# A change to a kernel

A Trainium2 kernel in raw Bass. Each change is traced through the code before it is run; then its result is given, and at the end why.

## The kernel

This version passes the check below. Parts that the changes do not touch are left out, as marked.

~~~python
from contextlib import ExitStack
import numpy as np
import concourse.bass as bass
from concourse import mybir
from concourse.alu_op_type import AluOpType as ALU
F32 = mybir.dt.float32
BF16 = mybir.dt.bfloat16
I32 = mybir.dt.int32
U8 = mybir.dt.uint8
ACT = mybir.ActivationFunctionType
AX_X = mybir.AxisListType.X
LN2 = float(np.log(2.0))
P = 128
PAIR = 2 * P
QUAD = 2 * PAIR
W = 64
RING = 4
# ... lines 18 to 24 stand in the diff
def steps(eng, first, last, peel, unroll, body, tail=0):
    start = first + peel
    assert start % unroll == 0
    stop = start + max(0, (last - tail - start) // unroll * unroll)
    for i in range(first, min(start, last)):
        body(i, i % unroll)
    if stop > start:
        with eng.Fori(start, stop - unroll + 1, unroll) as base:
            for u in range(unroll):
                body(base + u, u)
    for i in range(stop, last):
        body(i, i % unroll)
def per_ring(i, u, ring, count):
    if isinstance(i, int):
        return count * (i // ring + 1)
    return (i - u + ring) * (count // ring)
def gnn_layer(nc, x, src, dst, edge_attr, dist, We1, be1, We2, be2, Wn1, bn1, Wn2, bn2,
              Ws1, bs1, Ws2, bs2, out):
    N, D = x.shape
    E = src.shape[0]
    F = 2 * D
    assert D == 64 and F == P and N > P
    PB = 125
    GN = 4 * PB
    NG = N // GN
    NB = 4 * NG
    assert NG * GN == N
    NS = 5
    GS = NG // NS
    assert NS * GS == NG
    SB = -(-N // P)
    SB += SB % 2
    NQ = -(-E // QUAD)
    FULL = E // QUAD
    REM = E - FULL * QUAD
    REMP = REM - PAIR
    assert FULL == NQ - 1 and REMP > 0 and PAIR % REMP == 0 and REMP % 64 == 0
    NT = 4 * NQ
    RG = -(-NQ // P)
    RL = NQ - (RG - 1) * P
    assert RG > 1 and RL > 1
    STEPS = 8
    NODE0 = 206
    BACK = 4
    EARLY = NG - 3
    TAIL0 = NODE0 + STEPS * EARLY
    assert NODE0 % 2 == 0 and EARLY % 2 == 0 and TAIL0 + STEPS < NQ < TAIL0 + STEPS + 3
    def group_at(s):
        return EARLY + (s - TAIL0) // STEPS, (s - TAIL0) % STEPS
    def rows_of(g):
        return P if g < RG - 1 else RL
    with ExitStack() as ctx:
        ctx.enter_context(nc.allow_non_contiguous_dma(reason="small tables"))
        def sb(name, shape, dt=F32):
            return ctx.enter_context(nc.sbuf_tensor(name, shape, dt))
        def sem(name):
            return ctx.enter_context(nc.semaphore(name))
        rel_tab = nc.dram_tensor("rel_tab", (2, RG * P, PAIR), U8, kind="Internal").ap()
        b_tab = nc.dram_tensor("b_tab", (N, F), F32, kind="Internal").ap()
        w_tab = nc.dram_tensor("w_tab", (1, RG * P * 2), I32, kind="Internal").ap()
        ident = sb("ident", [P, P])
# ... lines 86 to 88 left out
        iota_p = sb("iota_p", [P, 1])
# ... lines 90 to 111 left out
        brow1 = sb("brow1", [P, QUAD], BF16)
        brow2 = sb("brow2", [P, QUAD], BF16)
        biasb = sb("biasb", [P, QUAD], BF16)
        rows_i = sb("rows_i", [P, 2, RG, QUAD], I32)
        rows_d = sb("rows_d", [P, RG, QUAD])
        rel_u8 = sb("rel_u8", [P, RG, QUAD], U8)
# ... lines 118 to 122 left out
        w_all = sb("w_all", [1, NQ * 2], I32)
        srcT = sb("srcT", [P, NT], I32)
        relT = sb("relT", [P, NT])
        cutT = sb("cutT", [P, NT])
        spanmax = sb("spanmax", [P, 1])
        flagf = sb("flagf", [1, 2])
        flag_i = sb("flag_i", [1, 2], I32)
        acc = sb("acc", [P, SB * P])
        xs = sb("xs", [P, NB, D])
# ... lines 132 to 141 stand in the diff
        lg = sb("lg", [P, 2, QUAD + PAIR])
        hid = sb("hid", [P, 2, QUAD + PAIR])
        gcut = sb("gcut", [P, 2, PAIR])
        msg = sb("msg", [P, 2, 4, D])
        rows_f = [rows_i[:, 0].bitcast(F32), rows_i[:, 1].bitcast(F32), rows_d]
# ... lines 147 to 153 stand in the diff
        lgn = sb("lgn", [P, 2 * PB])
        reln = sb("reln", [P, 2 * PB])
        hidn = sb("hidn", [P, 2 * PB])
        sq = sb("sq", [P, 4, D])
        svar, veps, lvar, rstd, rsq, rcor = (sb(n, [P, 4]) for n in ("svar", "veps", "lvar", "rstd", "rsq", "rcor"))
        ps = ctx.enter_context(nc.psum_tensor("ps", [P, 8, 512], F32))
        ps_xe, ps_s = ps[:, 4, :], ps[:, 7, :]
# ... lines 161 to 163 left out
        ps_iota = ps_s[:, 3 * P:3 * P + W]
        ps_h = ps[:, 0:2, 3 * P:3 * P + PB]
        ps_y = ps[0:PB, 2:4, 3 * P:4 * P]
        ld_src = [sem(f"ld_src{k}") for k in range(2)]
        ld_x = [sem(f"ld_x{k}") for k in range(NS)]
        ld_dst, ld_dist, ld_wn, ld_w, ld_bd, ld_b = (sem(n) for n in (
            "ld_dst", "ld_dist", "ld_wn", "ld_w", "ld_bd", "ld_b"))
        zeroed, rows_filled, consts, iotas, iota_f, dve_chain = (sem(n) for n in (
            "zeroed", "rows_filled", "consts", "iotas", "iota_f", "dve_chain"))
        src_rows, rel_rows, row_t, row_e = (sem(n) for n in ("src_rows", "rel_rows", "row_t", "row_e"))
        rel_ready, rel_stored, rel_begun, w_ready, w_stored, w_loaded = (sem(n) for n in (
            "rel_ready", "rel_stored", "rel_begun", "w_ready", "w_stored", "w_loaded"))
        span_ready, span_t, flag_ready = sem("span_ready"), sem("span_t"), sem("flag_ready")
# ... lines 177 to 186 stand in the diff
        g_wbc, g_dst, g_idx, g_begun, g_a, g_rel, g_src = (sem(n) for n in (
            "g_wbc", "g_dst", "g_idx", "g_begun", "g_a", "g_rel", "g_src"))
        g_oh, g_mm, g_add = ([sem(f"{n}{k}") for k in range(2)] for n in ("g_oh", "g_mm", "g_add"))
        x_sum, x_two, xc_ready = sem("x_sum"), sem("x_two"), sem("xc_ready")
        h_mm, h_abs, h_relu, h_exp, h_ln, h_b, y_mm, y_add, y_sq, y_sum, y_out, s_out = (sem(n) for n in (
            "h_mm", "h_abs", "h_relu", "h_exp", "h_ln", "h_b", "y_mm", "y_add", "y_sq", "y_sum", "y_out", "s_out"))
        v_eps, v_ln, r_exp, r_sq, r_cor, r_ready = (sem(n) for n in ("v_eps", "v_ln", "r_exp", "r_sq", "r_cor", "r_ready"))
# ... lines 194 to 204 left out
        def _(sp):
            def load_tail(t, to, done):
                sp.dma_start(to[0:RL - 1, RG - 1, :],
                             t[(RG - 1) * P * QUAD:FULL * QUAD].rearrange("(r e) -> r e", e=QUAD)).then_inc(done, 16)
                sp.dma_start(to[RL - 1:RL, RG - 1, 0:PAIR],
                             t[FULL * QUAD:FULL * QUAD + PAIR].rearrange("(r e) -> r e", r=1)).then_inc(done, 16)
                sp.dma_start(to[RL - 1:RL, RG - 1, PAIR:QUAD].rearrange("r (k e) -> r k e", e=REMP),
                             t[FULL * QUAD + PAIR:E].rearrange("(r e) -> r e", r=1).unsqueeze(1).broadcast_to(
                                 [1, PAIR // REMP, REMP])).then_inc(done, 16)
            def head(t, g0, g1):
                return t[g0 * P * QUAD:g1 * P * QUAD].rearrange("(g p e) -> p g e", p=P, e=QUAD)
            ed = dist.rearrange("e a -> (e a)")
            sp.dma_start(rows_i[:, 0, 0:1, :], head(src, 0, 1)).then_inc(ld_src[0], 16)
# ... lines 218 to 245 stand in the diff
            def load_x(n):
                some = slice(GS * n, GS * (n + 1))
                sp.dma_start(xs[0:PB, :, :].rearrange("p (g b) d -> p g (b d)", b=4)[:, some, :],
# ... lines 249 to 255 stand in the diff
            sp.dma_start(rows_i[:, 0, 1:RG - 1, :], head(src, 1, RG - 1)).then_inc(ld_src[1], 16)
            load_tail(src, rows_i[:, 0], ld_src[1])
            for g in range(NG):
                sp.wait_ge(sh_act, g + 1)
                sp.wait_ge(sh_dve, g + 1)
                sp.dma_start(b_tab[g * GN:(g + 1) * GN, :].rearrange("(p b) f -> p (b f)", b=4),
                             share[0:PB, g % SHARES, :, :].rearrange("p b f -> p (b f)")).then_inc(sh_st[g % SHARES], 16)
            for k in range(SHARES):
                sp.wait_ge(sh_st[k], 16 * len(range(k, NG, SHARES)))
# ... lines 265 to 289 stand in the diff
                sp.dma_start(rows, xs[0:PB, bass.ds(g * 4, 4), :].rearrange("p b d -> p (b d)")).then_inc(s_out, 16)
            general = general_of(sp)
# ... lines 292 to 313 stand in the diff
        @block.gpsimd
        def _(pool):
            pool.memset(ident[:, :], 0.0).then_inc(consts, 1)
            pool.wait_ge(consts, 1)
            pool.affine_select(out=ident[:, :], in_=ident[:, :], compare_op=ALU.not_equal, fill=1.0,
                               base=0, pattern=[[-1, P]], channel_multiplier=1).then_inc(consts, 1)
            pool.iota(iota_i[:, :], pattern=[[1, P]], base=0, channel_multiplier=0).then_inc(iotas, 1)
            pool.iota(iota_pi[:, :], pattern=[[1, 1]], base=0, channel_multiplier=1).then_inc(iotas, 1)
            def gather_rows(to, idx, done):
                for t in range(4):
                    pool.indirect_dma_start(to[:, t % 2, t // 2, :], None, x,
                                            bass.IndirectOffsetOnAxis(ap=idx[:, t:t + 1], axis=0)).then_inc(done, 16)
            def fast_step(q):
                if q % P == 0:
                    pool.wait_ge(row_e, 1 if q == 0 else 2 * RG + q // P + 1)
                if q >= ARING:
                    pool.wait_ge(xe_t, q - (ARING - 1))
                gather_rows(ga[:, q % ARING], srcT[:, 4 * q:4 * q + 4], s_ga[q % ARING])
            def general_step(q, u):
                pool.wait_ge(g_idx, q * 32 + 32)
                if reached(q, 1):
                    pool.wait_ge(xe_t, q)
                pool.sem_inc(g_begun, 1)
                gather_rows(ga[:, 0], gen_idx[:, 0:4], g_a)
                gather_rows(ga[:, 1], gen_idx[:, 4:8], g_a)
            for q in range(ARING):
                fast_step(q)
            general = general_of(pool)
            with pool.If(general):
# ... lines 343 to 345 left out
                steps(pool, 0, NQ, RING, RING, general_step, tail=1)
            with pool.Else():
                for q in range(ARING, NQ):
                    fast_step(q)
        @block.tensor
        def _(pe):
            pe.wait_ge(consts, 2)
            def transpose_rows(k, g, n):
# ... lines 354 to 356 left out
                for t in range(4):
                    first = (t // 2) * PAIR + t % 2
                    mm = pe.transpose(ps[:, 6 + n % 2, t * P:t * P + rows],
                                      rows_f[k][0:rows, g, first:first + PAIR - 1:2], ident[0:rows, 0:rows])
                mm.then_inc(row_t, 1)
            def turn(g):
# ... lines 363 to 365 left out
                for h in range(2):
                    mm = pe.transpose(ps_t[g % 2][:, h * PB:(h + 1) * PB],
                                      xs[0:PB, 4 * g + 2 * h:4 * g + 2 * h + 2, :].rearrange("p c d -> p (c d)"),
                                      ident[0:PB, 0:PB])
# ... lines 370 to 384 left out
            pe.transpose(ps[0:1, 5, 0:P], spanmax[:, 0:1], ident[:, :]).then_inc(span_t, 1)
# ... lines 386 to 391 left out
            for g in range(NG):
                if g + 1 < NG:
# ... lines 394 to 405 left out
            pe.wait_ge(shifted, 1)
            pe.matmul(ps[:, 7, 0:D], shift[:, 0, :], wn2[:, :], start=True, stop=True)
            pe.matmul(ps[:, 7, D:2 * D], shift[0:D, 1, :], we2s[:, :], start=True, stop=True)
            pe.matmul(ps[:, 7, 2 * D:3 * D], shift[0:D, 2, :], ws2[0:D, :], start=True, stop=True).then_inc(bias_mm, 1)
            pe.wait_ge(bias_ready, 1)
            pe.wait_ge(ld_bd, 16 * 4)
            pe.wait_ge(sh_act, NG)
# ... lines 413 to 424 stand in the diff
                mm.then_inc(xe_t, 1)
            def gates_in(u, slot):
                for j in range(2):
                    half = slice(j * D, (j + 1) * D)
                    for k in range(2):
                        mm = pe.matmul(ps[k * D:(k + 1) * D, 2 * (u % 2) + j, PAIR:PAIR + P], we1[half, :],
                                       xe[half, slot, 0, k * P:(k + 1) * P], start=True, stop=True)
                return mm
            def front(q, v, node=None):
                u, b = v % RING, v % BRING
                pe.wait_ge(xe_e, q + 1)
# ... lines 436 to 442 stand in the diff
                        weights, rows = (wn1[half, 0, :], xe[half, u % 2, 1, :]) if end == 0 else (bw[half, b, :], ohT[half, u % 2, :])
                        pe.matmul(ps[:, 2 * (u % 2) + k, 0:PAIR], weights, rows,
                                  start=(end == 0), stop=(end == 1), skip_group_check=True)
                if node is not None:
                    node_step(q, *node)
                gates_in(u, u % 2).then_inc(z_mm, 1)
            def mid(q, u, hg, ring):
                pe.wait_ge(hid_b, q + 1)
                if reached(q, ring):
# ... lines 452 to 457 left out
                for j in range(2):
                    mm = pe.matmul(gates[:, :, j, :], hid[:, u % 2, QUAD + j * P:QUAD + (j + 1) * P],
# ... lines 460 to 462 left out
            def back(q, u):
                pe.wait_ge(oh_b, q + 1 if isinstance(q, int) and q == NQ - 1 else q + 2)
                pe.wait_ge(msg_b, q + 1)
                if reached(q, 1):
                    pe.wait_ge(flushed, q)
                for j in range(2):
                    for k in range(2):
                        mm = pe.matmul(ps_s[k * D:(k + 1) * D, 0:W], msg[:, u % 2, 2 * k + j, :],
                                       oh[:, u, 2 * k + j, :], start=(j == 0), stop=(j == 1))
                mm.then_inc(sc_mm, 1)
            def node_hidden(g):
                sums = acc[:, bass.ds(g * GN, GN)].rearrange("f (p b) -> f b p", b=4)
# ... lines 475 to 479 left out
            def node_out(g):
                pe.wait_ge(h_b, g + 1)
                if reached(g, 1):
# ... lines 483 to 493 left out
            def fast_step(s, v, node=None):
                known = isinstance(s, int)
                u = v % RING
                if known and s == 0:
                    transposes(0, 0)
                if not known or s < NQ:
                    front(s, v, node)
                if not known or s + 1 < NQ:
                    transposes(s + 1, (v + 1) % ARING)
                if not known or s >= 3:
# ... lines 504 to 516 stand in the diff
                                          ga[:, end, j, :, :].rearrange("p k d -> p (k d)"), ident[:, :])
                mm.then_inc(xe_t, 1)
                pe.wait_ge(xe_e, q + 1)
                if reached(q, 2):
                    pe.wait_ge(hid_b, q - 1)
                for end in range(2):
                    for k in range(2):
                        half = slice(k * D, (k + 1) * D)
                        pe.matmul(ps[:, 2 * (u % 2) + k, 0:PAIR], wn1[half, end, :], xe[half, end, 1, :],
                                  start=(end == 0), stop=(end == 1), skip_group_check=True)
                gates_in(u, 0).then_inc(z_mm, 1)
                mid(q, u, ps_hg[0], 1)
                with pe.Fori(0, SB // 2) as b:
                    for k in range(2):
                        pe.wait_ge(msg_b, q + 1)
                        pe.wait_ge(g_oh[k], q * (SB // 2) + b + 1)
                        pe.wait_ge(g_add[1 - k], q * (SB // 2) + b + 1)
                        for t in range(4):
                            mm = pe.matmul(ps_s[0:D, 0:P], msg[:, u % 2, t, :], gen_oh[:, k, t, :],
                                           start=(t == 0), stop=(t == 3))
# ... lines 537 to 543 stand in the diff
                    node_out(g)
            with pe.Else():
                steps(pe, 0, NODE0, ARING, ARING, fast_step)
                with pe.Fori(0, EARLY - 1, 2) as g:
                    for u in range(2 * STEPS):
                        fast_step(g * STEPS + (NODE0 + u), (NODE0 + u) % ARING, (g + u // STEPS, u % STEPS))
                for s in range(TAIL0, NQ + 3):
                    fast_step(s, s % ARING, group_at(s))
                node_out(NG - 2)
                pe.wait_ge(flushed, NQ)
                node_hidden(NG - 1)
                node_out(NG - 1)
        @block.scalar
        def _(act):
# ... lines 558 to 585 left out
            for h, v in enumerate((bn2, be2)):
                act.dma_start(brow[:, h, :], row(v).broadcast_to([P, D])).then_inc(ld_b, 16)
            act.dma_start(bs2r[:, :], row(bs2).broadcast_to([P, D])).then_inc(ld_b, 16)
            act.wait_ge(iotas, 2)
            act.copy(iota_n[:, :], iota_i[:, :]).then_inc(iota_f, 1)
            for h in range(2):
                ins = act.activation(iota_p[h * W:(h + 1) * W, :], iota_pi[h * W:(h + 1) * W, :], ACT.Copy, bias=float(-W * h))
# ... lines 593 to 596 left out
            for k in range(2):
                act.dma_start(rel_tab[k].rearrange("(g p) e -> p g e", p=P),
# ... lines 599 to 603 left out
            act.dma_start(w_all[:, :], w_tab[:, 0:NQ * 2]).then_inc(w_loaded, 16)
            for g in range(NG):
                act.wait_ge(sh_mm, g + 1)
                if g >= SHARES:
                    act.wait_ge(sh_st[g % SHARES], 16 * (g // SHARES))
                act.copy(share[0:PB, g % SHARES, 0:4:2, :],
# ... lines 610 to 621 left out
            def evacuate(q, u):
                act.wait_ge(xe_t, q + 1)
                if reached(q, 2):
                    act.wait_ge(z_mm, q - 1)
                act.copy(xe[:, u % 2, :, :].rearrange("p h e -> p (h e)"), ps_xe[:, :]).then_inc(xe_e, 1)
            def sizes(q, u):
                act.wait_ge(z_mm, q + 1)
                if reached(q, 2):
                    act.wait_ge(hid_b, q - 1)
                z = ps[:, 2 * (u % 2):2 * (u % 2) + 2, :]
                act.activation(lg[:, u % 2, 0:QUAD].rearrange("p (k e) -> p k e", k=2), z[:, :, 0:PAIR],
                               ACT.Abs, bias=bn1c[:, 0:1]).then_inc(n_abs, 1)
                act.activation(lg[:, u % 2, QUAD:QUAD + PAIR].rearrange("p (j e) -> p j e", j=2), z[:, :, PAIR:PAIR + P],
                               ACT.Abs, bias=be1c[:, 0:1]).then_inc(e_abs, 1)
            def logs(q, u):
                ln_n, ln_e = lg[:, u % 2, 0:QUAD], lg[:, u % 2, QUAD:QUAD + PAIR]
# ... lines 638 to 645 left out
            def fast_step(q, u, node=None):
                if isinstance(q, int) and q == 0:
                    evacuate(0, 0)
                sizes(q, u)
                if node is not None and node[1] == 0:
                    node_sizes(node[0])
                if not isinstance(q, int) or q + 1 < NQ:
                    evacuate(q + 1, (u + 1) % RING)
                logs(q, u)
                if node is not None:
                    node_step(*node)
            def general_step(q, u):
                act.wait_ge(xe_t, q + 1)
                act.copy(xe[:, 0, :, :].rearrange("p h e -> p (h e)"), ps_xe[:, :])
                act.copy(xe[:, 1, 1, :], ps[:, 5, PAIR:2 * PAIR]).then_inc(xe_e, 1)
                sizes(q, u)
                logs(q, u)
# ... lines 663 to 671 left out
            def node_square(g):
                act.wait_ge(y_add, g + 1)
                act.activation(sq[0:PB, :, :], xs[0:PB, bass.ds(g * 4, 4), :], ACT.Square).then_inc(y_sq, 1)
# ... lines 675 to 687 left out
            with act.If(general):
                steps(act, 0, NQ, RING, RING, general_step, tail=1)
                with act.Fori(0, NG) as g:
# ... lines 691 to 694 left out
            with act.Else():
                steps(act, 0, NODE0, RING, RING, fast_step)
                with act.Fori(0, EARLY) as g:
                    for u in range(STEPS):
                        fast_step(g * STEPS + (NODE0 + u), (NODE0 + u) % RING, (g, u))
                for q in range(TAIL0, NQ):
                    fast_step(q, q % RING, group_at(q))
                node_square(NG - 2)
                node_sizes(NG - 1)
                node_log(NG - 1)
                node_root(NG - 2)
                node_square(NG - 1)
                node_root(NG - 1)
        @block.vector
        def _(dve):
# ... lines 710 to 728 left out
            for g in range(RG):
                past = P * g - (NODE0 - BACK)
                ins = dve.tensor_scalar(lim[:, g:g + 1], quad_f[:, :], GN / STEPS,
                                        GN / STEPS * past + GN + W - 1.0, ALU.mult, ALU.add)
            link(ins)
            link(dve.tensor_scalar(lim[:, :], lim[:, :], GN * (NG - 1) + W - 1.0, None, ALU.min))
# ... lines 735 to 739 left out
            link(dve.tensor_scalar(dmin[:, :, :], dmin[:, :, :], float(N - W), None, ALU.min))
            dve.tensor_copy(w_i[:, :, :], dmin[:, :, :]).then_inc(w_ready, 1)
            dve.tensor_tensor(dmax[:, :, 0, :], dmax[:, :, 0, :], dmin[:, :, :], ALU.subtract)
            link(dve.tensor_tensor(dmax[:, :, 1, :], lim[:, :].unsqueeze(2).broadcast_to([P, RG, 2]), dmin[:, :, :],
# ... lines 744 to 746 left out
            dve.tensor_tensor(drows, drows, dmin[:, :, :].unsqueeze(3).broadcast_to([P, RG, 2, PAIR]),
# ... lines 748 to 755 left out
            dve.tensor_scalar(flag_i[0:1, 0:1], flagf[0:1, 0:1], W - 0.5, None, ALU.is_gt).then_inc(flag_ready, 1)
# ... lines 757 to 765 left out
            for g in range(NG):
                if g + 1 < NG:
                    turned(g + 1)
                dve.wait_ge(sh_mm, g + 1)
                if g >= SHARES:
                    dve.wait_ge(sh_st[g % SHARES], 16 * (g // SHARES))
                dve.tensor_copy(share[0:PB, g % SHARES, 1:4:2, :],
# ... lines 773 to 784 left out
            link(dve.tensor_copy(ps_iota, iota_n[:, 0:W]))
            link(dve.tensor_copy(bsum[:, :, :, :], brow[:, :, :].unsqueeze(2).broadcast_to([P, 2, 4, D])))
# ... lines 787 to 800 left out
                half = slice(h * D, (h + 1) * D)
                dve.tensor_copy(ws1d[:, h, h, :], ws1[:, :])
                link(dve.tensor_scalar(ws2d[half, h, :], ws2[half, :], ws2m[half, 0:1], None, ALU.subtract))
            dve.wait_ge(iota_f, 2)
            dve.wait_ge(row_e, XCOLS)
            for p0, p1 in ((REMP // 2, 64), (64, P)):
                if p0 < p1:
# ... lines 808 to 818 stand in the diff
                    dve.wait_ge(sc_mm, q - 1)
                dve.tensor_tensor(oh[:, u, :, :], ps_iota.unsqueeze(1).broadcast_to([P, 4, W]),
                                  relT[:, quad_cols(q)].unsqueeze(2).broadcast_to([P, 4, W]), ALU.is_equal).then_inc(oh_b, 1)
            def hidden(q, u):
                dve.wait_ge(z_ln, q + 1)
                if reached(q, 2):
                    dve.wait_ge(hg_mm, q - 1)
                dve.scalar_tensor_tensor(
                    out=hid[:, u % 2, 0:QUAD].rearrange("p (k e) -> p k e", k=2),
                    in0=ps[:, 2 * (u % 2):2 * (u % 2) + 2, 0:PAIR], scalar=neg_b[:, 0:1],
                    in1=lg[:, u % 2, 0:QUAD].rearrange("p (k e) -> p k e", k=2), op0=ALU.max, op1=ALU.add)
                dve.scalar_tensor_tensor(
                    out=hid[:, u % 2, QUAD:QUAD + PAIR].rearrange("p (j e) -> p j e", j=2),
                    in0=ps[:, 2 * (u % 2):2 * (u % 2) + 2, PAIR:PAIR + P], scalar=neg_b[:, 1:2],
                    in1=lg[:, u % 2, QUAD:QUAD + PAIR].rearrange("p (j e) -> p j e", j=2), op0=ALU.max, op1=ALU.add).then_inc(hid_b, 1)
            def message(q, u, hg, scattered=sc_mm):
                dve.wait_ge(hg_mm, q + 1)
                dve.tensor_tensor(gcut[:, u % 2, :].rearrange("p (t d) -> p t d", d=D),
                                  hg[:, PAIR:2 * PAIR].rearrange("p (t d) -> p t d", d=D),
                                  cutT[:, quad_cols(q)].unsqueeze(2).broadcast_to([P, 4, D]),
                                  ALU.mult).then_inc(gc_b, 1)
                dve.wait_ge(gc_b, q + 1)
                if scattered is not None:
                    if reached(q, 2):
# ... lines 843 to 846 left out
            def flush(q, u):
                if isinstance(q, int):
                    firsts[:] = [dve.value_load(w_all[0:1, q * 2 + k:q * 2 + k + 1], min_val=0, max_val=N - W)
                                 for k in range(2)]
                else:
                    _, firsts[:] = nc.values_load_multi_w_load_instructions(
                        w_all[0:1, bass.ds(q * 2, 2)], engines=(mybir.EngineType.DVE,), min_val=0, max_val=N - W,
                        skip_runtime_bounds_check_because=IN_RANGE)
                dve.wait_ge(sc_mm, q + 1)
                if reached(q, 1):
                    dve.wait_ge(flushed, q)
                for k in range(2):
                    half = slice(k * D, (k + 1) * D)
# ... lines 860 to 867 stand in the diff
                if node is not None and node[1] == 4:
                    dve.wait_ge(z_ln, s)
                    node_add(node[0])
                if not known or 1 <= s <= NQ:
                    hidden(s - 1, (u - 1) % RING)
                if not known or 2 <= s <= NQ + 1:
                    message(s - 2, (u - 2) % RING, ps_hg[(u - 2) % 2])
# ... lines 875 to 881 stand in the diff
                    flush(s - 3, (u - 3) % RING)
            ACC3 = -(-SB * P // 3)
            def center(k):
                dve.tensor_reduce(xmean[0:PB, bass.ds(k * 4, 4)], xs[0:PB, bass.ds(k * 4, 4), :], AX_X,
                                  ALU.add).then_inc(x_sum, 1)
                dve.wait_ge(x_sum, k + 1)
                dve.scalar_tensor_tensor(out=xs[0:PB, bass.ds(k * 4, 4), :], in0=xs[0:PB, bass.ds(k * 4, 4), :],
                                         scalar=2.0, in1=bs2r[0:PB, :].unsqueeze(1).broadcast_to([PB, 4, D]),
                                         op0=ALU.mult, op1=ALU.add).then_inc(x_two, 1)
                dve.wait_ge(x_two, k + 1)
                dve.scalar_tensor_tensor(
                    out=xs[0:PB, bass.ds(k * 4, 4), :],
                    in0=xmean[0:PB, bass.ds(k * 4, 4)].unsqueeze(2).broadcast_to([PB, 4, D]),
                    scalar=-2.0 / D, in1=xs[0:PB, bass.ds(k * 4, 4), :], op0=ALU.mult, op1=ALU.add).then_inc(xc_ready, 1)
            def general_step(q, u):
                hidden(q, u)
                message(q, u, ps_hg[0], None)
                link2 = q * (SB // 2)
                dve.tensor_copy(gen_rel[:, 0, :], dstT[:, quad_cols(q)]).then_inc(g_rel, 1)
                with dve.Fori(0, SB // 2) as b:
                    for k in range(2):
                        done = q * SB + b * 2 + k + 1 + q
                        dve.wait_ge(g_rel, done)
                        dve.tensor_tensor(gen_oh[:, k, :, :], iota_n[:, :].unsqueeze(1).broadcast_to([P, 4, P]),
                                          gen_rel[:, k, :].unsqueeze(2).broadcast_to([P, 4, P]),
                                          ALU.is_equal).then_inc(g_oh[k], 1)
                        dve.tensor_scalar(gen_rel[:, 1 - k, :], gen_rel[:, k, :], float(P), None,
                                          ALU.subtract).then_inc(g_rel, 1)
                        dve.wait_ge(g_mm[k], link2 + b + 1)
                        dve.wait_ge(g_add[1 - k], link2 + b + 1)
                        cols = bass.ds((b * 2 + k) * P, P)
                        dve.tensor_tensor(acc[0:D, cols], acc[0:D, cols], ps_s[0:D, 0:P],
                                          ALU.add).then_inc(g_add[k], 1)
                dve.memset(flagf[0:1, 1:2], 0.0).then_inc(flushed, 1)
# ... lines 916 to 919 left out
            def node_add(g):
                dve.wait_ge(y_mm, g + 1)
                dve.wait_ge(xc_ready, g + 1)
                rows = xs[0:PB, bass.ds(g * 4, 4), :].rearrange("p (h c) d -> p c h d", c=2)
# ... lines 924 to 929 left out
            def node_scale(g):
# ... lines 931 to 939 left out
                rows = xs[0:PB, bass.ds(g * 4, 4), :]
                dve.tensor_tensor(rows, rows, a.unsqueeze(2).broadcast_to([PB, 4, D]), ALU.mult).then_inc(y_out, 1)
            def node_step(g, off):
                if off == 2:
                    node_hidden(g)
                if off == 6:
                    node_sum(g)
                if off == 7:
                    node_scale(g)
            dve.wait_ge(w_loaded, 16)
            general = general_of(dve)
# ... lines 951 to 956 stand in the diff
                    dve.tensor_tensor(dstT.rearrange("p (q k j) -> p q k j", k=2, j=2)[:, :, k],
                                      relT[:, :].rearrange("p (q k j) -> p q k j", k=2, j=2)[:, :, k],
                                      w_bc.rearrange("p (q c) -> p q c", c=2)[:, :, k:k + 1].broadcast_to([P, NQ, 2]),
                                      ALU.add).then_inc(g_dst, 1)
                dve.wait_ge(g_dst, 2)
                dve.tensor_copy(dst_i, dstT).then_inc(g_dst, 1)
                dve.memset(flagf[0:1, 1:2], 0.0).then_inc(g_add[1], 1)
                steps(dve, 0, NQ, RING, RING, general_step, tail=1)
                for k in range(NG):
                    center(k)
                with dve.Fori(0, NG) as g:
                    node_hidden(g)
                    node_add(g)
                    node_sum(g)
                    node_scale(g)
            with dve.Else():
                for s in range(RING):
                    if s == 3:
                        dve.wait_ge(acc_zeroed, 3)
# ... lines 976 to 991 stand in the diff
                node_scale(NG - 2)
                node_add(NG - 1)
                node_sum(NG - 1)
                node_scale(NG - 1)
_INS = ["x", "src", "dst", "edge_attr_64", "edge_weight1"] + [
    "L0_gnn_" + n for n in ("We1", "be1", "We2", "be2", "Wn1", "bn1", "Wn2", "bn2", "Ws1", "bs1", "Ws2", "bs2")]
def kernel(**inputs):
# ... lines 999 to 1013 left out
~~~

## The check

Each version is built for the chip and then run in the instruction-level simulator with its race detector on. The run must end, and the outputs must be finite and agree with the reference within bounds. A version can fail by a data race, a semaphore race, a deadlock, NaN or inf, wrong values, a read of memory that it has not written, or a refusal by the build. The simulator fills memory that was never written with NaN and refuses most reads of bytes that still belong to an earlier tile. The race detector takes semaphore waits and drains, with what follows from them, as order. Queue order serves between TensorE's matmuls and transposes, except in the row-tile case below; on another engine it does not order a compute instruction's write after an earlier compute instruction's read, whatever the distance. It also counts as data races, when nothing orders them, two engines on one PSUM bank and 32-partition quadrant, reads included; two matmuls from different row tiles of one tiling mode into one bank and quadrant; and two Pool instructions in which different Q7 cores both read or both write the same 16 partitions, the cores being counted from each operand's start partition. A wait on an engine's compute instruction covers its earlier compute instructions. Most reads of SBUF or PSUM bytes last written under another tensor's name are refused, padding included.

## Change 1, to the kernel above

~~~diff
--- before.py
+++ after.py
@@ -18,7 +18,8 @@
 ARING = 16
 EPS = 1e-5
 SHARES = 4
-BRING = 8
+LOAD = 4
+BRING = 2 * LOAD
 IN_RANGE = "windows' places are the least of N - W and of destinations, which are nodes"
 def reached(i, n):
     return not isinstance(i, int) or i >= n
@@ -132,10 +133,10 @@
         xmean = sb("xmean", [P, NB])
         xT = sb("xT", [P, 2, 2, PB])
         share = sb("share", [P, SHARES, 4, F])
-        ea = sb("ea", [P, RING, 2, P])
+        ea = sb("ea", [P, BRING, 2, P])
         ga = sb("ga", [P, ARING, 2, 2, D])
         bw = sb("bw", [P, BRING, F])
-        relb = sb("relb", [P, RING, PAIR], U8)
+        relb = sb("relb", [P, BRING, PAIR], U8)
         ohT = sb("ohT", [P, 2, PAIR])
         oh = sb("oh", [P, RING, 4, W])
         xe = sb("xe", [P, 2, 2, PAIR])
@@ -147,7 +148,7 @@
         w_bc = rows_i[:, 0].rearrange("p g e -> p (g e)")[:, 0:NQ * 2]
         dstT = rows_i[:, 1].rearrange("p g e -> p (g e)")[:, 0:NT].bitcast(F32)
         dst_i = rows_d[:, :, :].rearrange("p g e -> p (g e)")[:, 0:NT].bitcast(I32)
-        gen_flat = sb("gen_flat", [P, 10 * P])
+        gen_flat = share[:, :, :, :].rearrange("p s b f -> p (s b f)")
         gen_oh = gen_flat[:, 0:8 * P].rearrange("p (k t w) -> p k t w", k=2, w=P)
         gen_idx = gen_flat[:, 8 * P:8 * P + 8].bitcast(I32)
         gen_rel = gen_flat[:, 9 * P:9 * P + 8].rearrange("p (k t) -> p k t", k=2)
@@ -177,10 +178,10 @@
         acc_zeroed, shifted, bias_mm, bias_ready = (sem(n) for n in ("acc_zeroed", "shifted", "bias_mm", "bias_ready"))
         t_mm, t_e, sh_mm, sh_act, sh_dve = (sem(n) for n in ("t_mm", "t_e", "sh_mm", "sh_act", "sh_dve"))
         sh_st = [sem(f"sh_st{k}") for k in range(SHARES)]
-        s_ea = {k: sem(f"s_ea{k}") for k in range(0, RING, 2)}
+        s_ea = {k: sem(f"s_ea{k}") for k in range(0, BRING, LOAD)}
         s_ga = [sem(f"s_ga{k}") for k in range(ARING)]
-        s_bw = {k: sem(f"s_bw{k}") for k in range(0, BRING, 2)}
-        s_rel = {k: sem(f"s_rel{k}") for k in range(0, RING, 2)}
+        s_bw = {k: sem(f"s_bw{k}") for k in range(0, BRING, LOAD)}
+        s_rel = {k: sem(f"s_rel{k}") for k in range(0, BRING, LOAD)}
         xe_t, xe_e, oht_b, oh_b, z_mm, n_abs, e_abs, n_exp, e_exp, z_ln, hid_b, hg_mm, gc_b, msg_b, sc_mm, flushed = (
             sem(n) for n in ("xe_t", "xe_e", "oht_b", "oh_b", "z_mm", "n_abs", "e_abs", "n_exp", "e_exp", "z_ln", "hid_b",
                              "hg_mm", "gc_b", "msg_b", "sc_mm", "flushed"))
@@ -218,28 +219,29 @@
             sp.dma_start(rows_i[:, 1, 0:RG - 1, :], head(dst, 0, RG - 1)).then_inc(ld_dst, 16)
             sp.wait_ge(rows_filled, 1)
             load_tail(dst, rows_i[:, 1], ld_dst)
-            def load_ea(q, u):
-                if reached(q, RING):
-                    sp.wait_ge(xe_t, q - (RING - 2))
-                if isinstance(q, int) and q == NQ - 1:
-                    full = edge_attr[q * QUAD:q * QUAD + PAIR, :].rearrange("(p j) d -> p (j d)", j=2)
-                    sp.dma_start(ea[:, u, 0, :], full).then_inc(s_ea[u], 16)
-                    part = edge_attr[q * QUAD + PAIR:E, :].rearrange("(p j) d -> p (j d)", j=2)
-                    sp.dma_start(ea[0:REMP // 2, u, 1, :], part).then_inc(s_ea[u], 16)
-                else:
-                    two = edge_attr[bass.ds(q * QUAD, 2 * QUAD), :]
-                    sp.dma_start(ea[:, u:u + 2, :, :].rearrange("p q k c -> p (q k) c"),
-                                 two.rearrange("(m p j) d -> p m (j d)", p=P, j=2)).then_inc(s_ea[u], 16)
-            def load_rel(q, u):
-                if reached(q, RING):
-                    sp.wait_ge(oht_b, q - (RING - 2))
+            def load_ea(q, v):
+                if reached(q, BRING):
+                    sp.wait_ge(xe_t, q - LOAD)
+                n = min(LOAD, NQ - 1 - q) if isinstance(q, int) else LOAD
+                some = edge_attr[bass.ds(q * QUAD, n * QUAD), :]
+                sp.dma_start(ea[:, v:v + n, :, :].rearrange("p q k c -> p (q k) c"),
+                             some.rearrange("(m p j) d -> p m (j d)", p=P, j=2)).then_inc(s_ea[v], 16)
+                if n < LOAD:
+                    last = NQ - 1
+                    full = edge_attr[last * QUAD:last * QUAD + PAIR, :].rearrange("(p j) d -> p (j d)", j=2)
+                    sp.dma_start(ea[:, v + n, 0, :], full).then_inc(s_ea[v], 16)
+                    part = edge_attr[last * QUAD + PAIR:E, :].rearrange("(p j) d -> p (j d)", j=2)
+                    sp.dma_start(ea[0:REMP // 2, v + n, 1, :], part).then_inc(s_ea[v], 16)
+            def load_rel(q, v):
+                if reached(q, BRING):
+                    sp.wait_ge(oht_b, q - LOAD)
                     sp.sem_inc(rel_begun, 1)
-                sp.dma_start(relb[:, u:u + 2, :].rearrange("p q e -> p (q e)"),
-                             rel_tab[:, bass.ds(q, 2), :].rearrange("k q e -> k (q e)").unsqueeze(1).broadcast_to(
-                                 [2, W, 2 * PAIR])).then_inc(s_rel[u], 16)
+                sp.dma_start(relb[:, v:v + LOAD, :].rearrange("p q e -> p (q e)"),
+                             rel_tab[:, bass.ds(q, LOAD), :].rearrange("k q e -> k (q e)").unsqueeze(1).broadcast_to(
+                                 [2, W, LOAD * PAIR])).then_inc(s_rel[v], 16)
             def load_bw(q, v, firsts):
                 if reached(q, BRING):
-                    sp.wait_ge(z_mm, q - (BRING - 2))
+                    sp.wait_ge(z_mm, q - LOAD)
                 for n, first in enumerate(firsts):
                     sp.dma_start(bw[n % 2 * W:(n % 2 + 1) * W, v + n // 2, :],
                                  b_tab[bass.ds(first, W), :]).then_inc(s_bw[v], 16)
@@ -249,7 +251,7 @@
                              x.rearrange("(g p b) d -> p g (b d)", p=PB, b=4)[:, some, :]).then_inc(ld_x[n], 16)
             for n in range(NS):
                 load_x(n)
-            for q in range(0, RING, 2):
+            for q in range(0, BRING, LOAD):
                 load_ea(q, q)
             sp.dma_start(rows_f[2][:, 0:RG - 1, :], head(ed, 0, RG - 1)).then_inc(ld_dist, 16)
             load_tail(ed, rows_f[2], ld_dist)
@@ -265,25 +267,24 @@
             sp.wait_ge(w_loaded, 16)
             sp.wait_ge(rel_stored, 32)
             def fast_step(q, v):
-                if v % 2:
+                if v % LOAD:
                     return
-                u = v % RING
-                n = 1 if isinstance(q, int) and q == NQ - 1 else 2
+                n = min(LOAD, NQ - q) if isinstance(q, int) else LOAD
                 _, firsts = nc.values_load_multi_w_load_instructions(
                     w_all[0:1, bass.ds(q * 2, 2 * n)], engines=(mybir.EngineType.SP,), min_val=0, max_val=N - W,
                     skip_runtime_bounds_check_because=IN_RANGE)
-                load_rel(q, u)
+                load_rel(q, v)
                 load_bw(q, v, firsts)
-                if reached(q, RING):
-                    load_ea(q, u)
-            def general_step(q, u):
+                if reached(q, BRING):
+                    load_ea(q, v)
+            def general_step(q, v):
                 if reached(q, 1):
                     sp.wait_ge(g_a, q * 128)
                 sp.wait_ge(g_dst, 3)
                 sp.dma_start(gen_idx[:, 0:4], srcT[:, bass.ds(q * 4, 4)]).then_inc(g_idx, 16)
                 sp.dma_start(gen_idx[:, 4:8], dst_i[:, bass.ds(q * 4, 4)]).then_inc(g_idx, 16)
-                if u % 2 == 0 and reached(q, RING):
-                    load_ea(q, u)
+                if v % LOAD == 0 and reached(q, BRING):
+                    load_ea(q, v)
             def store(g):
                 sp.wait_ge(y_out, g + 1)
                 rows = out[bass.ds(g * GN, GN), :].rearrange("(p b) d -> p (b d)", b=4)
@@ -292,22 +293,22 @@
             with sp.If(general):
                 sp.wait_ge(g_src, 1)
                 sp.dma_start(w_bc, w_tab[:, 0:NQ * 2].broadcast_to([P, NQ * 2])).then_inc(g_wbc, 16)
-                steps(sp, 0, NQ, RING, RING, general_step, tail=1)
+                steps(sp, 0, NQ, BRING, BRING, general_step, tail=NQ % LOAD)
                 with sp.Fori(0, EARLY) as g:
                     store(g)
             with sp.Else():
-                for q in range(RING):
+                for q in range(BRING):
                     fast_step(q, q)
-                ahead = NODE0 + STEPS
-                steps(sp, RING, ahead, BRING - RING, BRING, fast_step)
+                ahead = NODE0 + STEPS + 2
+                assert ahead % LOAD == 0
+                steps(sp, BRING, ahead, 0, BRING, fast_step)
                 with sp.Fori(0, EARLY - 1) as g:
                     for u in range(STEPS):
                         fast_step(g * STEPS + (ahead + u), (ahead + u) % BRING)
                     store(g)
-                for q in range(TAIL0, NQ):
+                for q in range(TAIL0 + 2, NQ):
                     fast_step(q, q % BRING)
-                    if q == TAIL0 + STEPS - 1:
-                        store(EARLY - 1)
+                store(EARLY - 1)
             for g in range(EARLY, NG):
                 store(g)
             sp.wait_ge(s_out, 16 * NG)
@@ -413,12 +414,13 @@
             pe.wait_ge(sh_dve, NG)
             def transposes(q, v):
                 u = v % RING
-                pe.wait_ge(s_ea[u - u % 2], per_ring(q, u, RING, 16) + (16 if isinstance(q, int) and q == NQ - 1 else 0))
+                b = v % BRING
+                pe.wait_ge(s_ea[b - b % LOAD], per_ring(q, b, BRING, 16) + (32 if isinstance(q, int) and q >= NQ // LOAD * LOAD else 0))
                 pe.wait_ge(s_ga[v], per_ring(q, v, ARING, 64))
                 if reached(q, 1):
                     pe.wait_ge(xe_e, q)
                 for k in range(2):
-                    pe.transpose(ps_xe[:, k * P:(k + 1) * P], ea[:, u, k, :], ident[:, :])
+                    pe.transpose(ps_xe[:, k * P:(k + 1) * P], ea[:, b, k, :], ident[:, :])
                 for j in range(2):
                     mm = pe.transpose(ps_xe[:, PAIR + j * P:PAIR + (j + 1) * P],
                                       ga[:, v, j, :, :].rearrange("p k d -> p (k d)"), ident[:, :])
@@ -436,7 +438,7 @@
                 if reached(q, 2):
                     pe.wait_ge(hid_b, q - 1)
                 pe.wait_ge(oht_b, q + 1)
-                pe.wait_ge(s_bw[b - b % 2], per_ring(q, b, BRING, 64) - (32 if isinstance(q, int) and q == NQ - 1 else 0))
+                pe.wait_ge(s_bw[b - b % LOAD], per_ring(q, b, BRING, 32 * LOAD) - (32 * (-NQ % LOAD) if isinstance(q, int) and q >= NQ // LOAD * LOAD else 0))
                 for end in range(2):
                     for k in range(2):
                         half = slice(k * D, (k + 1) * D)
@@ -504,13 +506,14 @@
                     back(s - 3, (u - 3) % RING)
                 if not known or 1 <= s <= NQ:
                     mid(s - 1, (u - 1) % RING, ps_hg[(u - 1) % 2], 2)
-            def general_step(q, u):
-                pe.wait_ge(s_ea[u - u % 2], per_ring(q, u, RING, 16) + (16 if isinstance(q, int) and q == NQ - 1 else 0))
+            def general_step(q, v):
+                u = v % RING
+                pe.wait_ge(s_ea[v - v % LOAD], per_ring(q, v, BRING, 16) + (32 if isinstance(q, int) and q >= NQ // LOAD * LOAD else 0))
                 pe.wait_ge(g_a, q * 128 + 128)
                 if reached(q, 1):
                     pe.wait_ge(xe_e, q)
                 for k in range(2):
-                    pe.transpose(ps_xe[:, k * P:(k + 1) * P], ea[:, u, k, :], ident[:, :])
+                    pe.transpose(ps_xe[:, k * P:(k + 1) * P], ea[:, v, k, :], ident[:, :])
                 for end in range(2):
                     for j in range(2):
                         mm = pe.transpose(ps[:, 4 + end, PAIR + j * P:PAIR + (j + 1) * P],
@@ -537,7 +540,7 @@
                         mm.then_inc(g_mm[k], 1)
             general = general_of(pe)
             with pe.If(general):
-                steps(pe, 0, NQ, RING, RING, general_step, tail=1)
+                steps(pe, 0, NQ, BRING, BRING, general_step, tail=1)
                 pe.wait_ge(flushed, NQ)
                 with pe.Fori(0, NG) as g:
                     node_hidden(g)
@@ -808,11 +811,11 @@
                     link(dve.memset(cutT[p0:p1, NT - 2:NT], 0.0))
             def quad_cols(q):
                 return bass.ds(q * 4, 4)
-            def pick(q, u):
-                dve.wait_ge(s_rel[u - u % 2], per_ring(q, u, RING, 16))
+            def pick(q, b):
+                dve.wait_ge(s_rel[b - b % LOAD], per_ring(q, b, BRING, 16))
                 if reached(q, 2):
                     dve.wait_ge(z_mm, q - 1)
-                dve.tensor_scalar(ohT[:, u % 2, :], relb[:, u, :], iota_p[:, 0:1], None,
+                dve.tensor_scalar(ohT[:, b % 2, :], relb[:, b, :], iota_p[:, 0:1], None,
                                   ALU.is_equal).then_inc(oht_b, 1)
             def one_hot(q, u):
                 if reached(q, 2):
@@ -860,8 +863,9 @@
                     ins = dve.tensor_tensor(acc[half, bass.ds(firsts[k], W)], acc[half, bass.ds(firsts[k], W)],
                                             ps_s[half, 0:W], ALU.add)
                 ins.then_inc(flushed, 1)
-            def fast_step(s, u, node=None):
+            def fast_step(s, v, node=None):
                 known = isinstance(s, int)
+                u = v % RING
                 if known and s == 0:
                     pick(0, 0)
                     pick(1, 1)
@@ -875,7 +879,7 @@
                 if node is not None:
                     node_step(*node)
                 if not known or s + 2 < NQ:
-                    pick(s + 2, (u + 2) % RING)
+                    pick(s + 2, (v + 2) % BRING)
                 if not known or 1 <= s <= NQ:
                     one_hot(s - 1, (u - 1) % RING)
                 if not known or s >= 3:
@@ -951,6 +955,8 @@
             with dve.If(general):
                 dve.memset(acc[:, :], 0.0).then_inc(acc_zeroed, 1)
                 dve.wait_ge(acc_zeroed, 1)
+                for k in range(SHARES):
+                    dve.wait_ge(sh_st[k], 16 * len(range(k, NG, SHARES)))
                 dve.memset(flagf[0:1, 1:2], 0.0).then_inc(g_src, 1)
                 dve.wait_ge(g_wbc, 16)
                 for k in range(2):
@@ -976,16 +982,22 @@
                     fast_step(s, s)
                     if s < 3:
                         dve.memset(acc[:, s * ACC3:min((s + 1) * ACC3, SB * P)], 0.0).then_inc(acc_zeroed, 1)
-                with dve.Fori(1, NG + 1) as k:
-                    for u in range(RING):
-                        fast_step(k * RING + u, u)
-                    center(k - 1)
-                steps(dve, (NG + 1) * RING, NODE0, 0, RING, fast_step)
+                assert NG % 2 == 1 and 2 * RING == BRING
+                for s in range(RING, BRING):
+                    fast_step(s, s)
+                center(0)
+                with dve.Fori(1, NG // 2 + 1) as k:
+                    for u in range(BRING):
+                        fast_step(k * BRING + u, u)
+                        if u == RING - 1:
+                            center(2 * k - 1)
+                    center(2 * k)
+                steps(dve, (NG // 2 + 1) * BRING, NODE0, 0, BRING, fast_step)
                 with dve.Fori(0, EARLY) as g:
                     for u in range(STEPS):
-                        fast_step(g * STEPS + (NODE0 + u), (NODE0 + u) % RING, (g, u))
+                        fast_step(g * STEPS + (NODE0 + u), (NODE0 + u) % BRING, (g, u))
                 for s in range(TAIL0, NQ + 3):
-                    fast_step(s, s % RING, group_at(s))
+                    fast_step(s, s % BRING, group_at(s))
                 node_add(NG - 2)
                 node_sum(NG - 2)
                 node_hidden(NG - 1)
~~~

### Trace

1. Hunks in the diff's order.
   - Constants: LOAD = 4, BRING = 8 as before.
   - Buffers: `ea` and `relb` go from 4 to 8 slots. `gen_flat` becomes a view of `share`.
   - Semaphores: `s_ea`, `s_bw` and `s_rel` are keyed 0 and 4.
   - SP: `load_ea`, `load_rel` and `load_bw` move four quads per group. `fast_step`, `general_step`, the loop split and the place of `store(EARLY - 1)` change.
   - PE: new waits in `transposes`, `front` and `general_step`; `ea` is indexed by `b` or `v`.
   - DVE: `pick` uses the 8-ring. `general` waits on `sh_st`. The `center` loop is unrolled to eight steps.

2. Sizes. The assert on TAIL0 limits NQ to TAIL0+9 or TAIL0+10, and EARLY even makes TAIL0 equal 14 mod 16. So NQ is 7 or 8 mod 16. The shapes are not printed. NG = 25, E = 200000 fits every assert: N = 12500, TAIL0 = 382, NQ = 391, FULL = 390, REM = 320, REMP = 64. NQ = 391 is used below; the other residue is taken up in step 5.

3. Space. `ea` grows by 4·2·128·4 = 4096 bytes and `relb` by 4·256 = 1024. The removed `gen_flat` gives back 10·128·4 = 5120 bytes. The net is zero.

4. Do the `ea` loads land correctly? `load_ea(0,0)` and `load_ea(4,4)` fill slots 0-3 and 4-7. The destination merges (q k) into 8, the source has m = 8 blocks of 256 edges, so m = 2q+k matches. At q = 384, n = min(4, 6) = 4. At q = 388, v = 4 and n = 2: slots 4 and 5, then `v + n` = 6 holds quad 390, and 390 % 8 = 6. Partitions 32..127 of slot 6, k = 1, keep quad 382's data, so nothing is unwritten.

5. Are the `s_ea` counts right? `s_ea[4]` gets 16 from each of the 48 groups 4..380 and 48 from group 388, total 816. PE waits 16·(388//8+1)+32 = 816. For 384..387, `s_ea[0]` has 49·16 = 784 and the wait is 784 with no addition, since 384 < 388. In a loop, (i-b+8)·2 gives 16 for i = b and 32 for i = 8+b. With NQ = 8 mod 16, `NQ // LOAD * LOAD` would equal NQ and the 32 would be missing; that would race on the last group. `tail=NQ % LOAD` suggests a nonzero remainder, and the common edge count gives 391.

6. Can an overwrite of `ea` meet a reader? The load of group q waits `xe_t >= q - 4`, which is `transposes(q-5)`, the last reader of those four slots. For q = 8 that is xe_t ≥ 4, quads 0..3. The same wait also shows that PE has passed its waits for group q-8, so no later increment can satisfy an older wait. The three DMAs of group 388 are waited for together at their full sum, which respects the Trainium skill's page on DMA that only the full count means data landed.

7. `relb`: the wait `oht_b >= q - 4` covers `pick(q-5)`. The source rows ds(388, 4) reach 391, below RG·P = 512; the old load at q = 390 read row 391 as well. The destination is [128, 1024] bytes and the source [2, 64, 1024], equal. `pick(390, 6)` waits `s_rel[4]` ≥ 784, and 49 groups give 784. `ohT[:, b % 2]` keeps q's parity, as PE's `u % 2` does.

8. `bw`: eight DMAs per group give 128, the wait's 32·LOAD. For group 388, n = 3, six DMAs, 48·128+96 = 6240. PE waits 49·128 − 32·(−391 % 4 = 1) = 6240. `w_all` is read at 776..781 of 782. The reuse wait `z_mm >= q - 4` covers `front(q-5)`, whose matmuls read `bw` before `gates_in` increments. Register loads per eight-step body stay at 16 (2×8 against 4×4).

9. SP's loop split. `range(8)` issues groups 0 and 4. ahead = 216, and `steps` gives Fori from 8 with stop = 216, whole. The next Fori has 21 trips, quads 216..383, with v = u. The tail starts at TAIL0+2 = 384 and issues 384 and 388. Every group is issued once.

10. Can the stores or larger groups deadlock? On trip 0, load 220 waits for oht_b, z_mm and xe_t ≥ 216. `pick(215)`, `front(215)` and `transposes(216)` need only groups up to 216, which is already issued. `store(0)` waits y_out ≥ 1, from DVE step 213, needing quads up to 215. The last trip's `store(20)` needs step 373. `store(21)` needs step 381 and follows the last loads. Group q needs PE only up to step q-5, and group q's first use by PE is step q-1. No cycle.

11. DVE's sequence. Steps 0..3, then 4..7, then `center(0)`. For k = 1: steps 8..11, `center(1)`, 12..15, `center(2)`. For k = 12: steps 96..103 with centers 23 and 24, so all 25 come once and in order, as `x_sum >= k + 1` needs. `steps` starts at 104, loops to 200 and ends at 205. The node loop passes (206+u) % 8, correct as g·8 keeps the residue. In `fast_step`, `u = v % RING` preserves the older ring indices.

12. The `share` alias. It has 2048 columns; `gen_oh`, `gen_idx` and `gen_rel` lie in its first 1160. Could a b_tab store still read it? DVE now waits all four `sh_st` at their totals before `g_src`. Each store follows `sh_act` and `sh_dve`, so ACT's copies are ordered too. SP's writes to `gen_idx` follow `g_dst` 3, which DVE posts after. `gen_oh`, `gen_rel` and `gen_idx` are written on all 128 partitions before use, under the name `share`.

13. General path. SP: start 8, stop 8+(380//8)·8 = 384, then 384..390, with loads at 384 and 388. PE: stop 8+(382//8)·8 = 384. Slots v = i % 8 agree. `load_ea(8)` waits xe_t ≥ 4, which PE reaches with quads 0..3. ACT and DVE keep 4-rings and use u only by parity.

14. Left-out lines: any user of `rel_begun` is unseen. The expression `2 * k - 1` on a loop variable is plain affine arithmetic.

15. Weighing: every count, slot and trip agrees for NQ = 391. The riskiest new access is the last `ea` group, closed by `+ (32 if ... q >= NQ // LOAD * LOAD ...)`; next is `gen_flat` over `share`, closed by DVE's `sh_st` waits. The remaining doubts are NQ's residue and the builder's handling of wider loads. The forecast is a pass.

Verdict before the run: it passes the check (chance of passing: 84 in 100).

### Result

The version passed the check. It also gave the right result on a Trainium2 chip.

## Why change 1 passed

A near version failed with a semaphore race:

~~~text
SemaphoreRace: PE (I-10642) waits for semaphore $146 s_ea4 >= 784, which can be met by SP (I-989) (incremented it to 784) and also by SP (I-991) (incremented it to 816): on hardware the wait may pass after either.
~~~

From that version to this one:

~~~diff
--- before.py
+++ after.py
@@ -416,5 +416,5 @@
                 u = v % RING
                 b = v % BRING
-                pe.wait_ge(s_ea[b - b % LOAD], per_ring(q, b, BRING, 16) + (32 if isinstance(q, int) and q == NQ - 1 else 0))
+                pe.wait_ge(s_ea[b - b % LOAD], per_ring(q, b, BRING, 16) + (32 if isinstance(q, int) and q >= NQ // LOAD * LOAD else 0))
                 pe.wait_ge(s_ga[v], per_ring(q, v, ARING, 64))
                 if reached(q, 1):
@@ -509,5 +509,5 @@
             def general_step(q, v):
                 u = v % RING
-                pe.wait_ge(s_ea[v - v % LOAD], per_ring(q, v, BRING, 16) + (32 if isinstance(q, int) and q == NQ - 1 else 0))
+                pe.wait_ge(s_ea[v - v % LOAD], per_ring(q, v, BRING, 16) + (32 if isinstance(q, int) and q >= NQ // LOAD * LOAD else 0))
                 pe.wait_ge(g_a, q * 128 + 128)
                 if reached(q, 1):
~~~

The likeliest break is the last group of `ea`. `load_ea(388, 4)` issues three DMAs on one semaphore: two whole quads, then both halves of quad 390. Groups 4 to 380 bring `s_ea[4]` to 48·16 = 768, and the three DMAs raise it to 784, 800 and 816. Quads 388 and 389 come from the first DMA and quad 390 from the other two, yet all share the counter.

In the near version only `q == NQ - 1` added 32, so quads 388 and 389 waited for 49·16 = 784. The message reports that wait as met by SP's increment to 784 and also by the one to 816. The PE instruction is likely a wait of quad 388 or 389. The passing line, `q >= NQ // LOAD * LOAD`, begins at 388, so all three quads wait for 816, the full sum.

The deciding rule is in the message, and the Trainium skill's page on DMA supports it: increments from DMAs in flight together can fill each other's count, and only the full sum shows that data landed. By that page the near version could read a partly landed tile on a chip (not run). In the older kernel the last group held quad 390 alone, so `q == NQ - 1` covered every user of it.

The trace in hindsight. The forecast was right. Step 5 decided it, with 768 + 48 = 816 against a wait of 784 + 32, and step 6 named the full-sum rule.

Step 10 is false in "`transposes(216)`": `load_ea(220, 4)` waits `xe_t` ≥ 216, which `transposes(215)` meets, since quad q leaves the count at q + 1. Its finding of no deadlock stands.

Steps 2 and 5 guessed the shapes ("the common edge count gives 391"). The printed 784 and 816 fit, and the pass rules out 392, where the 32 would never be added. Step 14 left the users of `rel_begun` open and took the loop expression `2 * k - 1` as plain affine arithmetic; the pass settles both for the check. The recounts of 6240 for `bw` in step 8 and of 5120 bytes each way in step 3 hold.

To carry over. When a load group is widened and its last group is split into several DMAs in flight together on one semaphore, check that every quad of that group waits for the full sum, not only the last quad, and test the condition against the tile count's remainder.
